# A change to a kernel

A Trainium2 kernel in raw Bass. Each change is traced through the code before it is run; then its result is given, and at the end why.

## The inputs

From the reference program:

~~~python
kernel_name = 'mk_vit_tower_cls_d1_tok_img1024_r4_e984e3'
~~~

The reference program's inputs, by name, type and shape:

~~~text
x: float32 [32, 3, 96, 96]
cls_tok: float32 [1, 1, 256]
L0_tok_W: float32 [256, 768]
L0_tok_b: float32 [256]
L0_tok_class_token: float32 [1, 1, 256]
L0_tok_pos_embedding: float32 [1, 37, 256]
L0_attn_wq_lat: float32 [256, 64]
L0_attn_wk_lat: float32 [256, 64]
L0_attn_wv_lat: float32 [256, 64]
L0_attn_wq_heads: float32 [64, 256]
L0_attn_wk_heads: float32 [64, 256]
L0_attn_wv_heads: float32 [64, 256]
L0_attn_w_proj: float32 [256, 256]
L0_attn_b_proj: float32 [256]
L0_ffn_Win: float32 [256, 64]
L0_ffn_bin_: float32 [64]
L0_ffn_W1: float32 [64, 16]
L0_ffn_b1: float32 [64, 16]
L0_ffn_W2: float32 [64, 16]
L0_ffn_b2: float32 [64]
L0_ffn_Wout: float32 [64, 256]
L0_ffn_bout: float32 [256]
~~~

## The kernel

This version passes the check below. Parts that the changes do not touch are left out, as marked.

~~~python
from contextlib import ExitStack
import concourse.bass as bass
from concourse import mybir
F32 = mybir.dt.float32
BF16 = mybir.dt.bfloat16
ALU = mybir.AluOpType
ACT = mybir.ActivationFunctionType
AX_X = mybir.AxisListType.X
IMAGES = 32
PATCH = 16
GRID = 6
NP = GRID * GRID
T = NP + 2
D = 256
DC = D // 128
# ... lines 16 to 19 left out
HD = D // HEADS
STRIPS = HEADS // 2
# ... lines 22 to 27 stand in the diff
HALF = QT // 2
S3 = 3
CH = [(0, 3), (3, 3), (6, 2)]
# ... lines 31 to 33 left out
def build(nc, xT, wT, posT, tokb, clsT, pos0T, wq_lat, wk_lat, wv_lat, wq_heads, wk_heads, wv_heads,
          w_proj, b_proj, Win, bin_, W1, b1, W2, b2, Wout, bout, ident_c, causal_c, parity_c, block_c, out):
    with ExitStack() as ctx:
        def sb(name, shape, dt=F32):
            return ctx.enter_context(nc.sbuf_tensor(name, shape, dt))
        def ps(name, shape):
            return ctx.enter_context(nc.psum_tensor(name, shape, F32))
        def sem(name):
            return ctx.enter_context(nc.semaphore(name))
        ident = sb("ident", [128, 128])
# ... lines 44 to 53 left out
        wlat = sb("wlat", [128, DC, 3 * LAT])
# ... lines 55 to 61 stand in the diff
        fb1 = sb("fb1", [128, INNER])
        fw2 = sb("fw2", [128, INNER])
        fb2 = sb("fb2", [128, 1])
        neg_b1 = sb("neg_b1", [128, INNER])
# ... lines 66 to 78 stand in the diff
        xn = sb("xn", [HALF, 2, D])
        xnT = sb("xnT", [128, DC, QT])
        lat_qk = sb("lat_qk", [128, QT])
        lat_v = sb("lat_v", [LAT, QB, S3, T])
        Qm = sb("Qm", [128, DC, QB, 2, T])
        Kt = sb("Kt", [128, DC, QB, T])
        Vc = sb("Vc", [S3 * T, QB, D])
        Vbd = sb("Vbd", [S3 * T, QB, STRIPS, 2, VW])
        smax = sb("smax", [HALF, ROWS, QB * DC])
        P = sb("P", [HALF, QB, STRIPS, T])
        PT = sb("PT", [S3 * T, QB, len(CH), 2 * T])
# ... lines 90 to 98 stand in the diff
        xn2 = sb("xn2", [HALF, 2, D])
        xn2T = sb("xn2T", [128, DC, QT])
        s = sb("s", [128, HALF])
# ... lines 102 to 133 stand in the diff
        lat_done, lat_kept = sem("lat_done"), sem("lat_kept")
        V_done, V_copied, V_kept = sem("V_done"), sem("V_copied"), sem("V_kept")
        Q_done, Q_kept = sem("Q_done"), sem("Q_kept")
        K_done, K_kept = sem("K_done"), sem("K_kept")
        S_done, max_done, sub_done, exp_done = sem("S_done"), sem("max_done"), sem("sub_done"), sem("exp_done")
# ... lines 139 to 160 stand in the diff
            sp.dma_start(w_tok[:], wT).then_inc(w_tok_in, 16)
            sp.dma_start(posb[:], posT).then_inc(setup_in, 16)
            sp.dma_start(tok_bias[:], tokb).then_inc(setup_in, 16)
            sp.dma_start(cls2[:], clsT).then_inc(setup_in, 16)
# ... lines 165 to 185 stand in the diff
                rows = slice(64 * t, 64 * t + 64)
                pool.dma_start(wout[rows, :], Wout).then_inc(ffn_in, 16)
                pool.dma_start(fbin[rows, :], bin_.rearrange("(m a) -> m a", a=1)).then_inc(ffn_in, 16)
                pool.dma_start(fw1[rows, :], W1).then_inc(ffn_in, 16)
# ... lines 190 to 197 stand in the diff
            pool.wait_ge(heads_in, 16 * 7)
            for b in range(QB):
                pool.tensor_copy(Vbd[:, b, :, :, HD], block[:].unsqueeze(2).to_broadcast([S3 * T, STRIPS, 2]))\
                    .then_inc(set_pool, 1)
            pool.wait_ge(ffn_in, 16 * 14)
# ... lines 203 to 214 stand in the diff
                for i in range(2):
                    pool.wait_ge(V_copied, 2 * q + i + 1)
                    for b in (2 * i, 2 * i + 1):
                        last = pool.tensor_tensor(
                            Vbd[:, b, :, :, 0:HD], Vc[:, b, :].rearrange("p (s a d) -> p s a d", s=STRIPS, a=2),
# ... lines 220 to 247 stand in the diff
            act.dma_start(causal[:], causal_c).then_inc(heads_in, 16)
# ... lines 249 to 253 left out
            act.dma_start(wqk_heads[LAT:128, :], wk_heads).then_inc(heads_in, 16)
# ... lines 255 to 281 stand in the diff
                                   scale=parity[:, a:a + 1]).then_inc(Q_kept, 1)
                act.wait_ge(K_done, q + 1)
                act.activation(Kt[:].rearrange("p c b t -> p (c b t)"), k_ps, ACT.Copy).then_inc(K_kept, 1)
            def exponentials(q):
                for r in range(ROWS):
                    act.wait_ge(sub_done, ROWS * q + r + 1)
# ... lines 288 to 294 stand in the diff
                    act.activation(PT[:, 2 * i:2 * i + 2, :, :], PT_ps[i], ACT.Copy).then_inc(PT_kept, 1)
            def keep_yT(q):
                act.wait_ge(yT_done, q + 1)
                for u in range(2):
                    act.activation(yT[:].rearrange("p c (t u) n -> p c t u n", u=2)[:, :, :, u, :],
                                   yT_ps[u], ACT.Copy).then_inc(yT_kept, 1)
# ... lines 301 to 324 stand in the diff
            dve.memset(rsum[:], 1.0).then_inc(set_dve, 1)
            dve.wait_ge(setup_in, 16 * 4)
            for c in range(DC):
                dve.tensor_scalar(posb[:, c, :], posb[:, c, :], tok_bias[:, c:c + 1], None, ALU.add).then_inc(set_dve, 1)
            for b in range(QB):
                dve.tensor_copy(hT[:, :, b, 0], cls2[:, :, 0]).then_inc(set_dve, 1)
                dve.tensor_tensor(hT[:, :, b, 1], cls2[:, :, 1], pos0[:], ALU.add).then_inc(set_dve, 1)
            dve.wait_ge(heads_in, 16 * 7)
            dve.tensor_copy(ident_bf[:], ident[0:HALF, 0:HALF]).then_inc(set_dve, 1)
            dve.tensor_copy(causal_bf[:], causal[:].unsqueeze(1).to_broadcast([HALF, QB * DC, T])).then_inc(set_dve, 1)
            dve.wait_ge(psum_clear, 1)
# ... lines 336 to 379 stand in the diff
                    for u in range(2):
# ... lines 381 to 387 stand in the diff
                    dve.tensor_tensor(y[:, t, :].rearrange("p (s a d) -> p s a d", s=STRIPS, a=2),
# ... lines 389 to 450 stand in the diff
        @blk.tensor
        def _(pe):
            mm = pe.matmul
            pe.wait_ge(heads_in, 16 * 7)
# ... lines 455 to 464 stand in the diff
                                  start=(k == 0), stop=(k == KC - 1))
# ... lines 466 to 477 stand in the diff
                        last = pe.transpose(xnT_ps[:, c, t * HALF:(t + 1) * HALF], xn[:, t, c * 128:(c + 1) * 128],
                                            ident[0:HALF, 0:HALF])
# ... lines 480 to 486 stand in the diff
                    last = mm(lv_ps.rearrange("p b t -> p (b t)"), wlat[:, c, 2 * LAT:3 * LAT], xnT[:, c, :],
                              start=(c == 0), stop=(c == DC - 1))
# ... lines 489 to 502 stand in the diff
                last.then_inc(Q_done, 1)
                for c in range(DC):
                    last = mm(k_ps[:, c * QT:(c + 1) * QT], wqk_heads[LAT:128, c * 128:(c + 1) * 128],
                              lat_qk[LAT:128, :], start=True, stop=True)
                last.then_inc(K_done, 1)
# ... lines 508 to 514 stand in the diff
                for n in range(QB * DC):
                    b, c = divmod(n, DC)
                    for r in range(ROWS):
                        strip = slice(32 * r, 32 * r + 32)
                        last = mm(scores[:, r, n, :], Qm[strip, c, b, :, :].rearrange("p a t -> p (a t)"),
                                  Kt[strip, c, b, :], start=False, stop=(n == QB * DC - 1), skip_group_check=True)
                        if n == QB * DC - 1:
# ... lines 522 to 530 stand in the diff
                            last = pe.transpose(PT_ps[i][0:n * T, b, j, :],
# ... lines 532 to 541 stand in the diff
                        for a in range(2):
                            for u in range(2):
                                b = 2 * t + u
                                last = mm(y_ps[t][64 * u:64 * u + T, s0:s0 + n, a, :],
                                          PT[0:n * T, b, j, a * T:(a + 1) * T], Vbd[0:n * T, b, s0:s0 + n, a, :],
                                          start=True, stop=True)
                    last.then_inc(y_done, 1)
            def y_transposes(q):
                pe.wait_ge(y_made, 2 * q + 2)
                pe.nop(nofuse=True)
                for t in range(2):
                    for c in range(DC):
                        for u in range(2):
# ... lines 555 to 624 stand in the diff
    from concourse.bass_utils import run_bass_kernel_spmd as run
    a = {k: np.ascontiguousarray(v) for k, v in inputs.items()}
    def halves(v):
        return v.reshape(DC, 128, -1).transpose(1, 0, 2)
    x = a["x"].reshape(NQ, QB, 3, GRID, PATCH, GRID, PATCH).transpose(0, 2, 4, 6, 1, 3, 5)
    x = x.reshape(NQ, KC, 128, QB * NP).transpose(0, 2, 1, 3).reshape(NQ, 128, KC * QB * NP)
    key, row = np.arange(T), np.arange(HALF) % T
    arrays = {
# ... lines 633 to 635 left out
        "tokb": halves(a["L0_tok_b"][:, None])[:, :, 0],
        "clsT": halves(np.concatenate([a["cls_tok"][0], a["L0_tok_class_token"][0]]).T),
        "pos0T": halves(a["L0_tok_pos_embedding"][0, :1].T)[:, :, 0],
    }
    for name in ("wq_lat", "wk_lat", "wv_lat", "wq_heads", "wk_heads", "wv_heads", "w_proj", "b_proj"):
# ... lines 641 to 646 stand in the diff
    arrays["block_c"] = (np.arange(S3 * T)[:, None] // T == np.arange(STRIPS)[None, :] % S3).astype(np.float32)
    nc = bacc.Bacc("TRN2", target_bir_lowering=False, num_devices=1)
    feed, aps = {}, []
    for name, v in arrays.items():
# ... lines 651 to 657 stand in the diff
~~~

## The check

Each version is built for the chip and then run in the instruction-level simulator with its race detector on. The run must end, and the outputs must be finite and agree with the reference within bounds. A version can fail by a data race, a semaphore race, a deadlock, NaN or inf, wrong values, a read of memory that it has not written, or a refusal by the build. The simulator fills memory that was never written with NaN and refuses most reads of bytes that still belong to an earlier tile.

## Change 1, to the kernel above

~~~diff
--- before.py
+++ after.py
@@ -22,6 +22,7 @@
 ROWS = 4
 M = 64
 INNER = 16
+ACT_INNER = 10
 QB = 4
 NQ = IMAGES // QB
 QT = QB * T
@@ -55,7 +56,7 @@
         wqk_heads = sb("wqk_heads", [128, D])
         wvh = sb("wvh", [LAT, D])
         wproj = sb("wproj", [128, DC, D])
-        bproj = sb("bproj", [HALF, D])
+        bproj = sb("bproj", [128, DC])
         win = sb("win", [128, DC, M])
         fbin = sb("fbin", [128, 1])
         fw1 = sb("fw1", [128, INNER])
@@ -66,13 +67,12 @@
         w2b1 = sb("w2b1", [128, INNER])
         gconst = sb("gconst", [128, 2])
         wout = sb("wout", [128, D])
-        boutb = sb("boutb", [HALF, D])
+        boutb = sb("boutb", [128, DC])
         minus_half = sb("minus_half", [HALF, 2])
         x_sb = sb("x_sb", [128, KC, QB * NP])
         hT = sb("hT", [128, DC, QB, T])
-        h = sb("h", [HALF, 2, D])
-        hb = sb("hb", [HALF, 2, D])
-        stats1 = sb("stats1", [HALF, 2, 6])
+        h_bias = sb("h_bias", [128, NQ, DC, QT])
+        st1 = sb("st1", [HALF, 2, 6])
         mv1 = sb("mv1", [HALF, 2, 2])
         ve1 = sb("ve1", [HALF, 2])
         rstd1 = sb("rstd1", [HALF, 2])
@@ -90,9 +90,9 @@
         rsum = sb("rsum", [64 + T, 2, STRIPS * 2])
         y = sb("y", [64 + T, 2, D])
         yT = sb("yT", [128, DC, QB, T])
-        h2 = sb("h2", [HALF, 2, D])
-        h2b = sb("h2b", [HALF, 2, D])
-        stats2 = sb("stats2", [HALF, 2, 6])
+        h2T = sb("h2T", [128, DC, QT])
+        h2_bias = sb("h2_bias", [128, NQ, DC, QT])
+        st2 = sb("st2", [HALF, 2, 6])
         mv2 = sb("mv2", [HALF, 2, 2])
         ve2 = sb("ve2", [HALF, 2])
         rstd2 = sb("rstd2", [HALF, 2])
@@ -102,32 +102,33 @@
         hid = sb("hid", [128, INNER, HALF])
         hidw = sb("hidw", [128, INNER + 1, HALF])
         g = sb("g", [128, HALF])
-        o = sb("o", [HALF, 2, D])
+        o = sb("o", [128, DC, 2, HALF])
         bank = ps("bank", [128, 8, 512])
         scores = bank[0:HALF, 0:ROWS, 0:QB * DC * T].rearrange("p r (n k) -> p r n k", k=T)
-        q_ps = bank[:, 0, 0:DC * QT]
-        k_ps = bank[:, 1, 0:DC * QT]
-        v_ps = [bank[0:S3 * T, 2 + i, :].rearrange("p (b d) -> p b d", b=2) for i in range(2)]
         hT_ps = bank[:, 4, 0:DC * QB * NP].rearrange("p (c n) -> p c n", c=DC)
-        PT_ps = [bank[0:S3 * T, 5 + i, 0:2 * len(CH) * 2 * T].rearrange("p (b j n) -> p b j n", b=2, j=len(CH))
+        xn2T_ps = bank[:, 5, 0:DC * QT].rearrange("p (c n) -> p c n", c=DC)
+        o_ps = [bank[:, 6 + t, 0:DC * HALF].rearrange("p (c n) -> p c n", c=DC) for t in range(2)]
+        PT_ps = [bank[0:S3 * T, i, 0:2 * len(CH) * 2 * T].rearrange("p (b j n) -> p b j n", b=2, j=len(CH))
                  for i in range(2)]
-        h_ps = bank[0:HALF, 7, :].rearrange("p (t d) -> p t d", t=2)
+        h_ps = bank[0:HALF, 2, :].rearrange("p (t d) -> p t d", t=2)
+        s_ps = bank[:, 3, 0:HALF]
         y_ps = [bank[0:64 + T, 4 + t, 0:STRIPS * 2 * VW].rearrange("p (s a v) -> p s a v", s=STRIPS, a=2)
                 for t in range(2)]
-        xnT_ps = bank[:, 6, 0:DC * QT].rearrange("p (c n) -> p c n", c=DC)
+        v_ps = [bank[0:S3 * T, 6 + i, :].rearrange("p (b d) -> p b d", b=2) for i in range(2)]
+        yT_ps = [bank[:, u, 0:DC * 2 * T].rearrange("p (c t n) -> p c t n", c=DC, t=2) for u in range(2)]
+        xnT_ps = bank[:, 3, 0:DC * QT].rearrange("p (c n) -> p c n", c=DC)
+        q_ps = bank[:, 4, 0:DC * QT]
+        k_ps = bank[:, 5, 0:DC * QT]
+        proj_ps = bank[:, 6, 0:DC * QT].rearrange("p (c n) -> p c n", c=DC)
         lqk_ps = bank[:, 7, 0:QT]
         lv_ps = bank[0:LAT, 7, QT:2 * QT].rearrange("p (b t) -> p b t", b=QB)
-        yT_ps = [bank[:, 4 + u, 0:DC * 2 * T].rearrange("p (c t n) -> p c t n", c=DC, t=2) for u in range(2)]
-        o_ps = [bank[0:HALF, 6 + t, 0:D] for t in range(2)]
-        proj_ps = bank[0:HALF, 4, :].rearrange("p (t d) -> p t d", t=2)
-        xn2T_ps = bank[:, 5, 0:DC * QT].rearrange("p (c n) -> p c n", c=DC)
-        s_ps = bank[:, 6, 0:HALF]
+        h2_ps = bank[0:HALF, 5, :].rearrange("p (t d) -> p t d", t=2)
         w_tok_in, setup_in, heads_in, proj_in, ffn_in = (
             sem("w_tok_in"), sem("setup_in"), sem("heads_in"), sem("proj_in"), sem("ffn_in"))
         x_in = sem("x_in")
         psum_clear, set_dve, set_pool = sem("psum_clear"), sem("set_dve"), sem("set_pool")
         hT_done, hT_kept = sem("hT_done"), sem("hT_kept")
-        h_done, h_kept = sem("h_done"), sem("h_kept")
+        h_done = sem("h_done")
         st1_done, mv1_done, ve1_done, rstd1_done, xn_made = (
             sem("st1_done"), sem("mv1_done"), sem("ve1_done"), sem("rstd1_done"), sem("xn_made"))
         xnT_done, xnT_kept = sem("xnT_done"), sem("xnT_kept")
@@ -139,22 +140,27 @@
         PT_done, PT_kept = sem("PT_done"), sem("PT_kept")
         y_done, rsum_done, y_made = sem("y_done"), sem("rsum_done"), sem("y_made")
         yT_done, yT_kept = sem("yT_done"), sem("yT_kept")
-        proj_done, h2_made = sem("proj_done"), sem("h2_made")
-        hb_made, h2b_made = sem("hb_made"), sem("h2b_made")
+        proj_done, h2T_made, h2_done = sem("proj_done"), sem("h2T_made"), sem("h2_done")
+        h_bias_made, h2_bias_made = sem("h_bias_made"), sem("h2_bias_made")
         st2_done, mv2_done, ve2_done, rstd2_done, xn2_made = (
             sem("st2_done"), sem("mv2_done"), sem("ve2_done"), sem("rstd2_done"), sem("xn2_made"))
         xn2T_done, xn2T_kept = sem("xn2T_done"), sem("xn2T_kept")
         s_done, s_kept = sem("s_done"), sem("s_kept")
-        hid_made, hidw_made, g_made = sem("hid_made"), sem("hidw_made"), sem("g_made")
+        act_hid, dve_hid = sem("act_hid"), sem("dve_hid")
+        hidw_made, g_made = sem("hidw_made"), sem("g_made")
         o_done, o_made, o_out = sem("o_done"), sem("o_made"), sem("o_out")
+        o_free = sem("o_free")
         x_v = xT.rearrange("q p n -> q p n")
-        out_v = out.rearrange("(q i) t d -> q (i t) d", i=QB).rearrange("q (a r) d -> q r a d", a=2)
         blk = ctx.enter_context(nc.Block())
+        def again(n):
+            return not isinstance(n, int) or n >= 1
         def steps(eng, step):
-            step(0, first=True)
-            with eng.Fori(1, NQ - 1) as i:
-                step(i)
-            step(NQ - 1, last=True)
+            step(0, lambda n: 0 <= n < NQ)
+            step(1, lambda n: 0 <= n < NQ)
+            with eng.Fori(2, NQ - 2) as q:
+                step(q, lambda n: True)
+            step(NQ - 2, lambda n: 0 <= n < NQ)
+            step(NQ - 1, lambda n: 0 <= n < NQ)
         @blk.sync
         def _(sp):
             sp.dma_start(x_sb[:].rearrange("p k n -> p (k n)"), x_v[0]).then_inc(x_in, 16)
@@ -165,21 +171,26 @@
             sp.dma_start(pos0[:], pos0T).then_inc(setup_in, 16)
             sp.dma_start(wproj[:], w_proj.rearrange("(c p) n -> p c n", p=128)).then_inc(proj_in, 16)
             sp.dma_start(win[:], Win.rearrange("(c p) n -> p c n", p=128)).then_inc(proj_in, 16)
+            sp.sem_inc(o_free, 1)
             def load(q):
                 sp.wait_ge(hT_done, q)
                 sp.dma_start(x_sb[:].rearrange("p k n -> p (k n)"),
                              x_v[bass.ds(q, 1)].rearrange("a p n -> (a p) n")).then_inc(x_in, 16)
             def store(q):
                 sp.wait_ge(o_made, q + 1)
-                sp.dma_start(out_v[bass.ds(q, 1)].rearrange("a r t d -> (a r) t d"), o[:]).then_inc(o_out, 16)
-            def step(i, first=False, last=False):
-                if not last:
-                    load(i + 1)
-                if not first:
-                    store(i - 1)
+                sp.dma_start(out[bass.ds(q, 1)].rearrange("a p n -> (a p) n"),
+                             o[:].rearrange("p c t n -> p (c t n)")).then_inc(o_out, 16)
+                sp.wait_ge(o_out, 16 * (q + 1))
+                sp.sem_inc(o_free, 1)
+            def step(q, have):
+                if have(q + 2):
+                    load(q + 2)
+                if have(q - 2):
+                    store(q - 2)
+            load(1)
             steps(sp, step)
+            store(NQ - 2)
             store(NQ - 1)
-            sp.wait_ge(o_out, 16 * NQ)
         @blk.gpsimd
         def _(pool):
             for t in range(2):
@@ -190,8 +201,8 @@
                 pool.dma_start(fb1[rows, :], b1).then_inc(ffn_in, 16)
                 pool.dma_start(fw2[rows, :], W2).then_inc(ffn_in, 16)
                 pool.dma_start(fb2[rows, :], b2.rearrange("(m a) -> m a", a=1)).then_inc(ffn_in, 16)
-            pool.dma_start(bproj[:], b_proj.rearrange("(a n) -> a n", a=1).broadcast_to([HALF, D])).then_inc(ffn_in, 16)
-            pool.dma_start(boutb[:], bout.rearrange("(a n) -> a n", a=1).broadcast_to([HALF, D])).then_inc(ffn_in, 16)
+            pool.dma_start(bproj[:], b_proj).then_inc(ffn_in, 16)
+            pool.dma_start(boutb[:], bout).then_inc(ffn_in, 16)
             pool.memset(minus_half[:], -0.5).then_inc(set_pool, 1)
             pool.memset(Vbd[:], 0.0).then_inc(set_pool, 1)
             pool.wait_ge(set_pool, 2)
@@ -203,12 +214,18 @@
             def rstd(ve, r, ready, done, n):
                 pool.wait_ge(ready, n + 1)
                 pool.tensor_tensor(r[:], ve[:], minus_half[:], ALU.pow).then_inc(done, 1)
-            def weigh_hidden(q):
-                pool.wait_ge(hid_made, q + 1)
-                if not isinstance(q, int) or q >= 1:
-                    pool.wait_ge(g_made, q)
-                pool.tensor_tensor(hidw[:, 0:INNER, :], hid[:],
-                                   fw2[:].unsqueeze(2).to_broadcast([128, INNER, HALF]), ALU.mult).then_inc(hidw_made, 1)
+            def weigh_hidden(q, part):
+                rows = slice(0, INNER // 2) if part == 0 else slice(INNER // 2, INNER)
+                if part == 0:
+                    pool.wait_ge(act_hid, 2 * q + 1)
+                    if again(q):
+                        pool.wait_ge(g_made, q)
+                else:
+                    pool.wait_ge(act_hid, 2 * q + 2)
+                    pool.wait_ge(dve_hid, q + 1)
+                n = INNER // 2
+                pool.tensor_tensor(hidw[:, rows, :], hid[:, rows, :],
+                                   fw2[:, rows].unsqueeze(2).to_broadcast([128, n, HALF]), ALU.mult).then_inc(hidw_made, 1)
             def spread_v(q, first_quad=False):
                 if not first_quad:
                     pool.wait_ge(y_done, 2 * q)
@@ -220,28 +237,34 @@
                             block[:].unsqueeze(2).unsqueeze(3).to_broadcast([S3 * T, STRIPS, 2, HD]), ALU.mult)
                 last.then_inc(V_kept, 1)
             def add_bproj(q):
-                pool.wait_ge(h_kept, q + 1)
-                pool.tensor_tensor(hb[:], h[:], bproj[:].unsqueeze(1).to_broadcast([HALF, 2, D]), ALU.add).then_inc(hb_made, 1)
-            rstd(ve1, rstd1, ve1_done, rstd1_done, 0)
+                pool.wait_ge(hT_kept, q + 1)
+                pool.tensor_tensor(h_bias[:, bass.ds(q, 1), :, :].rearrange("p a c n -> p (a c) n"),
+                                   hT[:].rearrange("p c b t -> p c (b t)"),
+                                   bproj[:].unsqueeze(2).to_broadcast([128, DC, QT]), ALU.add).then_inc(h_bias_made, 1)
+            def add_bout(q):
+                pool.wait_ge(h2T_made, q + 1)
+                pool.tensor_tensor(h2_bias[:, bass.ds(q, 1), :, :].rearrange("p a c n -> p (a c) n"), h2T[:],
+                                   boutb[:].unsqueeze(2).to_broadcast([128, DC, QT]), ALU.add).then_inc(h2_bias_made, 1)
+            def norm1(q):
+                rstd(ve1, rstd1, ve1_done, rstd1_done, q)
+                add_bproj(q)
+            norm1(0)
             spread_v(0, first_quad=True)
-            add_bproj(0)
-            def step(i, first=False, last=False):
-                if not last:
-                    rstd(ve1, rstd1, ve1_done, rstd1_done, i + 1)
-                if not first:
-                    weigh_hidden(i - 1)
-                if not last:
-                    spread_v(i + 1)
-                rstd(ve2, rstd2, ve2_done, rstd2_done, i)
-                pool.wait_ge(h2_made, i + 1)
-                if not last:
-                    add_bproj(i + 1)
-                if not first:
-                    pool.wait_ge(o_made, i)
-                pool.tensor_tensor(h2b[:], h2[:], boutb[:].unsqueeze(1).to_broadcast([HALF, 2, D]), ALU.add)\
-                    .then_inc(h2b_made, 1)
+            norm1(1)
+            def step(q, have):
+                if have(q + 2):
+                    norm1(q + 2)
+                if have(q - 1):
+                    weigh_hidden(q - 1, 0)
+                if have(q + 1):
+                    spread_v(q + 1)
+                if have(q - 1):
+                    weigh_hidden(q - 1, 1)
+                rstd(ve2, rstd2, ve2_done, rstd2_done, q)
+                add_bout(q)
             steps(pool, step)
-            weigh_hidden(NQ - 1)
+            weigh_hidden(NQ - 1, 0)
+            weigh_hidden(NQ - 1, 1)
         @blk.scalar
         def _(act):
             act.dma_start(ident[:], ident_c).then_inc(heads_in, 16)
@@ -255,27 +278,25 @@
             act.dma_start(wvh[:], wv_heads).then_inc(heads_in, 16)
             act.wait_ge(heads_in, 16 * 7)
             act.wait_ge(psum_clear, 1)
-            def keep_h(q):
-                act.wait_ge(h_done, q + 1)
-                if not isinstance(q, int) or q >= 1:
-                    act.wait_ge(hb_made, q)
-                    act.wait_ge(xn_made, 2 * q)
-                act.activation(h[:], h_ps, ACT.Copy).then_inc(h_kept, 1)
             def keep_xnT(q):
                 act.wait_ge(xnT_done, q + 1)
                 act.activation(xnT[:], xnT_ps, ACT.Copy).then_inc(xnT_kept, 1)
             def keep_lat(q):
                 act.wait_ge(lat_done, q + 1)
+                if again(q):
+                    act.wait_ge(K_done, q)
                 act.activation(lat_qk[:], lqk_ps, ACT.Copy).then_inc(lat_kept, 1)
                 act.activation(lat_v[:], lv_ps.unsqueeze(2).to_broadcast([LAT, QB, S3, T]), ACT.Copy).then_inc(lat_kept, 1)
             def copy_v(q):
-                if not isinstance(q, int) or q >= 1:
+                if again(q):
                     act.wait_ge(V_kept, q)
                 for i in range(2):
                     act.wait_ge(V_done, 2 * q + i + 1)
                     act.activation(Vc[:, 2 * i:2 * i + 2, :], v_ps[i], ACT.Copy).then_inc(V_copied, 1)
             def keep_qk(q):
                 act.wait_ge(Q_done, q + 1)
+                if again(q):
+                    act.wait_ge(S_done, ROWS * q)
                 for a in range(2):
                     act.activation(Qm[:, :, :, a, :].rearrange("p c b t -> p (c b) t"),
                                    q_ps.rearrange("p (n t) -> p n t", t=T), ACT.Copy,
@@ -288,7 +309,7 @@
                     Pr = P[:].rearrange("p b (c r) k -> p b c r k", r=ROWS)[:, :, :, r, :]
                     act.activation(Pr, Pr, ACT.Exp, scale=SCALE).then_inc(exp_done, 1)
             def keep_PT(q):
-                if not isinstance(q, int) or q >= 1:
+                if again(q):
                     act.wait_ge(y_done, 2 * q)
                 for i in range(2):
                     act.wait_ge(PT_done, 2 * q + i + 1)
@@ -301,24 +322,44 @@
             def keep_xn2T(q):
                 act.wait_ge(xn2T_done, q + 1)
                 act.activation(xn2T[:], xn2T_ps, ACT.Copy).then_inc(xn2T_kept, 1)
-            keep_h(0)
+            def hidden(q, part):
+                if part == 0:
+                    act.wait_ge(s_kept, q + 1)
+                    if again(q):
+                        act.wait_ge(hidw_made, 2 * q)
+                for k in range(ACT_INNER // 2 * part, ACT_INNER // 2 * (part + 1)):
+                    last = act.activation(hid[:, k, :], s[:], ACT.Relu, bias=fb1[:, k:k + 1],
+                                          scale=fw1[:, k:k + 1])
+                last.then_inc(act_hid, 1)
             keep_xnT(0)
             keep_lat(0)
             copy_v(0)
             keep_qk(0)
-            def step(i, first=False, last=False):
-                exponentials(i)
-                keep_PT(i)
-                if not last:
-                    keep_h(i + 1)
-                    keep_xnT(i + 1)
-                    keep_lat(i + 1)
-                keep_yT(i)
-                if not last:
-                    copy_v(i + 1)
-                    keep_qk(i + 1)
-                keep_xn2T(i)
+            keep_xnT(1)
+            keep_lat(1)
+            act.wait_ge(ffn_in, 16 * 14)
+            def step(q, have):
+                exponentials(q)
+                if have(q - 1):
+                    keep_xn2T(q - 1)
+                keep_PT(q)
+                if have(q - 1):
+                    hidden(q - 1, 0)
+                if have(q + 1):
+                    copy_v(q + 1)
+                keep_yT(q)
+                if have(q + 2):
+                    keep_xnT(q + 2)
+                if have(q + 1):
+                    keep_qk(q + 1)
+                if have(q - 1):
+                    hidden(q - 1, 1)
+                if have(q + 2):
+                    keep_lat(q + 2)
             steps(act, step)
+            keep_xn2T(NQ - 1)
+            hidden(NQ - 1, 0)
+            hidden(NQ - 1, 1)
         @blk.vector
         def _(dve):
             dve.memset(bank[:], 0.0).then_inc(psum_clear, 1)
@@ -336,44 +377,57 @@
             dve.wait_ge(set_dve, 3 + 2 * QB + 2)
             def keep_hT(q):
                 dve.wait_ge(hT_done, q + 1)
-                if not isinstance(q, int) or q >= 1:
+                if again(q):
                     dve.wait_ge(h_done, q)
-                dve.tensor_tensor(hT[:].rearrange("p c b t -> p c b t")[:, 0, :, 2:T],
+                    dve.wait_ge(h_bias_made, q)
+                dve.tensor_tensor(hT[:, 0, :, 2:T],
                                   hT_ps[:, 0, :].rearrange("p (b n) -> p b n", b=QB),
                                   posb[:, 0, :].unsqueeze(1).to_broadcast([128, QB, NP]), ALU.add)
                 dve.tensor_tensor(hT[:, 1, :, 2:T],
                                   hT_ps[:, 1, :].rearrange("p (b n) -> p b n", b=QB),
                                   posb[:, 1, :].unsqueeze(1).to_broadcast([128, QB, NP]), ALU.add).then_inc(hT_kept, 1)
-            def norm(src, stats, mv, ve, r, dst, st_done, mv_done, ve_done, r_done, made, n, kept, free):
-                dve.wait_ge(kept, n + 1)
-                for t in range(2):
-                    dve.bn_stats(stats[:, t, :], src[:, t, :]).then_inc(st_done, 1)
+            def stats(src, st, mv, ve, st_done, mv_done, ve_done, n, ready):
+                dve.wait_ge(ready, n + 1)
+                for t in range(2):
+                    dve.bn_stats(st[:, t, :], src[:, t, :]).then_inc(st_done, 1)
                 dve.wait_ge(st_done, 2 * n + 2)
                 dve.nop(nofuse=True)
                 for t in range(2):
-                    dve.bn_aggr(mv[:, t, :], stats[:, t, :]).then_inc(mv_done, 1)
+                    dve.bn_aggr(mv[:, t, :], st[:, t, :]).then_inc(mv_done, 1)
                 dve.wait_ge(mv_done, 2 * n + 2)
                 dve.tensor_scalar(ve[:], mv[:, :, 1], EPS, None, ALU.add).then_inc(ve_done, 1)
+            def normalize(src, mv, r, dst, r_done, made, n, free):
                 dve.wait_ge(r_done, n + 1)
-                if not isinstance(n, int) or n >= 1:
+                if again(n):
                     dve.wait_ge(free, n)
                 for t in range(2):
                     dve.tensor_scalar(dst[:, t, :], src[:, t, :], mv[:, t, 0:1], r[:, t:t + 1],
                                       ALU.subtract, ALU.mult).then_inc(made, 1)
-            def norm1(q):
-                norm(h, stats1, mv1, ve1, rstd1, xn, st1_done, mv1_done, ve1_done, rstd1_done, xn_made, q, h_kept, xnT_done)
+            def stats1(q):
+                stats(h_ps, st1, mv1, ve1, st1_done, mv1_done, ve1_done, q, h_done)
+            def normalize1(q):
+                normalize(h_ps, mv1, rstd1, xn, rstd1_done, xn_made, q, xnT_done)
+            def stats2(q):
+                stats(h2_ps, st2, mv2, ve2, st2_done, mv2_done, ve2_done, q, h2_done)
+            def normalize2(q):
+                normalize(h2_ps, mv2, rstd2, xn2, rstd2_done, xn2_made, q, xn2T_done)
             def softmax(q):
-                if not isinstance(q, int) or q >= 1:
+                if again(q):
                     dve.wait_ge(PT_done, 2 * q)
-                for r in range(ROWS):
+                def row_max(r):
                     dve.wait_ge(S_done, ROWS * q + r + 1)
                     dve.tensor_reduce(smax[:, r, :], scores[:, r, :, :], AX_X, ALU.max).then_inc(max_done, 1)
-                for r in range(ROWS):
+                def subtract(r):
                     dve.wait_ge(max_done, ROWS * q + r + 1)
                     dve.tensor_tensor(P[:].rearrange("p b (c r) k -> p b c r k", r=ROWS)[:, :, :, r, :],
                                       scores[:, r, :, :].rearrange("p (b c) k -> p b c k", b=QB),
                                       smax[:, r, :].rearrange("p (b c) -> p b c", b=QB).unsqueeze(3)
                                       .to_broadcast([HALF, QB, DC, T]), ALU.subtract).then_inc(sub_done, 1)
+                row_max(0)
+                for r in range(1, ROWS):
+                    row_max(r)
+                    subtract(r - 1)
+                subtract(ROWS - 1)
             def weighted_values(q):
                 for t in range(2):
                     dve.wait_ge(y_done, 2 * q + t + 1)
@@ -381,7 +435,7 @@
                         rows = slice(64 * u, 64 * u + T)
                         last = dve.reciprocal(rsum[rows, t, :].rearrange("p (s a) -> p s a", a=2), y_ps[t][rows, :, :, HD])
                     last.then_inc(rsum_done, 1)
-                if not isinstance(q, int) or q >= 1:
+                if again(q):
                     dve.wait_ge(yT_done, q)
                 for t in range(2):
                     dve.wait_ge(rsum_done, 2 * q + t + 1)
@@ -389,62 +443,77 @@
                                       y_ps[t][:, :, :, 0:HD],
                                       rsum[:, t, :].rearrange("p (s a) -> p s a", a=2).unsqueeze(3)
                                       .to_broadcast([64 + T, STRIPS, 2, HD]), ALU.mult).then_inc(y_made, 1)
-            def residual_norm2(q):
+            def residual2(q):
                 dve.wait_ge(proj_done, q + 1)
-                dve.wait_ge(hb_made, q + 1)
-                if not isinstance(q, int) or q >= 1:
-                    dve.wait_ge(h2b_made, q)
-                dve.tensor_tensor(h2[:], proj_ps, hb[:], ALU.add).then_inc(h2_made, 1)
-                norm(h2, stats2, mv2, ve2, rstd2, xn2, st2_done, mv2_done, ve2_done, rstd2_done, xn2_made, q,
-                     h2_made, xn2T_done)
+                dve.wait_ge(h_bias_made, q + 1)
+                if again(q):
+                    dve.wait_ge(h2_done, q)
+                    dve.wait_ge(h2_bias_made, q)
+                dve.tensor_tensor(h2T[:], proj_ps, h_bias[:, bass.ds(q, 1), :, :].rearrange("p a c n -> p (a c) n"),
+                                  ALU.add).then_inc(h2T_made, 1)
+            def keep_s(q):
+                dve.wait_ge(s_done, q + 1)
+                if again(q):
+                    dve.wait_ge(hidw_made, 2 * q)
+                dve.tensor_scalar(s[:], s_ps, fbin[:, 0:1], None, ALU.add).then_inc(s_kept, 1)
             def hidden(q):
-                dve.wait_ge(s_done, q + 1)
-                dve.tensor_scalar(s[:], s_ps, fbin[:, 0:1], None, ALU.add).then_inc(s_kept, 1)
                 dve.wait_ge(s_kept, q + 1)
-                if not isinstance(q, int) or q >= 1:
-                    dve.wait_ge(hidw_made, q)
-                for k in range(INNER):
+                for k in range(ACT_INNER, INNER):
                     last = dve.tensor_scalar(hid[:, k, :], s[:], fw1[:, k:k + 1], neg_b1[:, k:k + 1], ALU.mult, ALU.max)
-                last.then_inc(hid_made, 1)
+                last.then_inc(dve_hid, 1)
             def sum_hidden(q):
-                dve.wait_ge(hidw_made, q + 1)
-                if not isinstance(q, int) or q >= 1:
+                dve.wait_ge(hidw_made, 2 * q + 2)
+                if again(q):
                     dve.wait_ge(o_done, q)
                 dve.tensor_reduce(g[:], hidw[:].rearrange("p k n -> p n k"), AX_X, ALU.add).then_inc(g_made, 1)
             def result(q):
                 dve.wait_ge(o_done, q + 1)
-                dve.wait_ge(h2b_made, q + 1)
-                if not isinstance(q, int) or q >= 1:
-                    dve.wait_ge(o_out, 16 * q)
-                for t in range(2):
-                    last = dve.tensor_tensor(o[:, t, :], o_ps[t], h2b[:, t, :], ALU.add)
+                dve.wait_ge(h2_bias_made, q + 1)
+                dve.wait_ge(o_free, q + 1)
+                for t in range(2):
+                    last = dve.tensor_tensor(
+                        o[:, :, t, :], o_ps[t],
+                        h2_bias[:, bass.ds(q, 1), :, t * HALF:(t + 1) * HALF].rearrange("p a c n -> p (a c) n"), ALU.add)
                 last.then_inc(o_made, 1)
-            keep_hT(0)
+            def norm1(q):
+                keep_hT(q)
+                stats1(q)
+                normalize1(q)
             norm1(0)
+            norm1(1)
             dve.wait_ge(ffn_in, 16 * 14)
             dve.tensor_scalar(neg_b1[:], fb1[:], -1.0, None, ALU.mult).then_inc(set_dve, 1)
             dve.tensor_tensor(w2b1[:], fw2[:], fb1[:], ALU.mult).then_inc(set_dve, 1)
             dve.wait_ge(set_dve, 3 + 2 * QB + 4)
-            dve.tensor_reduce(gconst[:, 0:1], w2b1[:], AX_X, ALU.add).then_inc(set_dve, 1)
+            dve.tensor_reduce(gconst[:, 0:1], w2b1[:, ACT_INNER:], AX_X, ALU.add).then_inc(set_dve, 1)
             dve.wait_ge(set_dve, 3 + 2 * QB + 5)
             dve.tensor_tensor(gconst[:, 1:2], gconst[:, 0:1], fb2[:], ALU.add).then_inc(set_dve, 1)
             dve.wait_ge(set_dve, 3 + 2 * QB + 6)
             dve.tensor_copy(hidw[:, INNER, :], gconst[:, 1:2].to_broadcast([128, HALF])).then_inc(set_dve, 1)
             dve.wait_ge(set_dve, 3 + 2 * QB + 7)
-            def step(i, first=False, last=False):
-                softmax(i)
-                if not last:
-                    keep_hT(i + 1)
-                if not first:
-                    hidden(i - 1)
-                if not last:
-                    norm1(i + 1)
-                weighted_values(i)
-                if not first:
-                    sum_hidden(i - 1)
-                    result(i - 1)
-                residual_norm2(i)
+            def step(q, have):
+                softmax(q)
+                if have(q + 2):
+                    keep_hT(q + 2)
+                if have(q - 2):
+                    result(q - 2)
+                if have(q - 1):
+                    keep_s(q - 1)
+                if have(q + 2):
+                    stats1(q + 2)
+                weighted_values(q)
+                if have(q + 2):
+                    normalize1(q + 2)
+                if have(q - 1):
+                    hidden(q - 1)
+                residual2(q)
+                stats2(q)
+                if have(q - 1):
+                    sum_hidden(q - 1)
+                normalize2(q)
             steps(dve, step)
+            result(NQ - 2)
+            keep_s(NQ - 1)
             hidden(NQ - 1)
             sum_hidden(NQ - 1)
             result(NQ - 1)
@@ -455,10 +524,10 @@
             pe.wait_ge(w_tok_in, 16 * 4)
             pe.wait_ge(psum_clear, 1)
             pe.wait_ge(set_dve, 3 + 2 * QB + 2)
-            def patches(q):
+            def patches(q, first=False):
                 pe.wait_ge(x_in, 16 * (q + 1))
-                if not isinstance(q, int) or q >= 2:
-                    pe.wait_ge(h2_made, q - 1)
+                if not first:
+                    pe.wait_ge(Q_kept, 2 * (q - 1))
                 for c in range(DC):
                     for k in range(KC):
                         last = mm(hT_ps[:, c, :], w_tok[:, k, c * 128:(c + 1) * 128], x_sb[:, k, :],
@@ -466,12 +535,16 @@
                 last.then_inc(hT_done, 1)
             def token_major(q):
                 pe.wait_ge(hT_kept, q + 1)
+                if again(q):
+                    pe.wait_ge(xn_made, 2 * q)
                 for t in range(2):
                     for c in range(DC):
                         last = pe.transpose(h_ps[:, t, c * 128:(c + 1) * 128],
                                             hT[:, c, 2 * t:2 * t + 2, :].rearrange("p b t -> p (b t)"), ident[:])
                 last.then_inc(h_done, 1)
             def xn_transposes(q):
+                if not isinstance(q, int) or q >= 3:
+                    pe.wait_ge(s_kept, q - 2)
                 for t in range(2):
                     pe.wait_ge(xn_made, 2 * q + t + 1)
                     for c in range(DC):
@@ -480,7 +553,8 @@
                 last.then_inc(xnT_done, 1)
             def latents(q):
                 pe.wait_ge(xnT_kept, q + 1)
-                pe.wait_ge(h_kept, q + 1)
+                if again(q):
+                    pe.wait_ge(V_copied, 2 * q)
                 for c in range(DC):
                     mm(lqk_ps, wlat[:, c, 0:2 * LAT], xnT[:, c, :], start=(c == 0), stop=(c == DC - 1))
                 for c in range(DC):
@@ -489,14 +563,16 @@
                 last.then_inc(lat_done, 1)
             def values(q):
                 pe.wait_ge(lat_kept, 2 * q + 2)
-                if not isinstance(q, int) or q >= 1:
-                    pe.wait_ge(sub_done, ROWS * q)
+                if not isinstance(q, int) or q >= 3:
+                    pe.wait_ge(o_made, q - 2)
                 for i in range(2):
                     for b in range(2):
                         last = mm(v_ps[i][:, b, :], lat_v[:, 2 * i + b, :, :].rearrange("p s t -> p (s t)"), wvh[:],
                                   start=True, stop=True)
                     last.then_inc(V_done, 1)
             def queries_keys(q):
+                if again(q):
+                    pe.wait_ge(y_made, 2 * q)
                 for c in range(DC):
                     last = mm(q_ps[:, c * QT:(c + 1) * QT], wqk_heads[0:LAT, c * 128:(c + 1) * 128],
                               lat_qk[0:LAT, :], start=True, stop=True)
@@ -508,7 +584,12 @@
             def all_scores(q):
                 pe.wait_ge(Q_kept, 2 * q + 2)
                 pe.wait_ge(K_kept, q + 1)
-                pe.wait_ge(V_copied, 2 * q + 2)
+                if again(q):
+                    pe.wait_ge(yT_kept, 2 * q)
+                if not isinstance(q, int) or q + 1 < NQ:
+                    pe.wait_ge(xnT_kept, q + 2)
+                else:
+                    pe.wait_ge(s_kept, q - 1)
                 for r in range(ROWS):
                     mm(scores[:, r, :, :].rearrange("p n k -> p (n k)"), ident_bf[:],
                        causal_bf[:].rearrange("p n k -> p (n k)"), start=True, stop=False, skip_group_check=True)
@@ -522,9 +603,6 @@
                             last.then_inc(S_done, 1)
             def p_transposes(q):
                 pe.wait_ge(exp_done, ROWS * (q + 1))
-                if not isinstance(q, int) or q >= 1:
-                    pe.wait_ge(xn2T_kept, q)
-                    pe.wait_ge(s_kept, q)
                 for i in range(2):
                     for b in range(2):
                         for j, (s0, n) in enumerate(CH):
@@ -532,10 +610,12 @@
                                                 P[:, 2 * i + b, s0:s0 + n, :].rearrange("p s k -> p (s k)"),
                                                 ident[0:HALF, 0:HALF])
                     last.then_inc(PT_done, 1)
-            def attend(q):
+            def attend(q, has_h, has_xn2):
                 pe.wait_ge(V_kept, q + 1)
-                if not isinstance(q, int) or q < NQ - 1:
-                    pe.wait_ge(hT_kept, q + 2)
+                if has_h:
+                    pe.wait_ge(hT_kept, q + 3)
+                if has_xn2:
+                    pe.wait_ge(xn2T_kept, q)
                 for t in range(2):
                     pe.wait_ge(PT_kept, 2 * q + 2)
                     for j, (s0, n) in enumerate(CH):
@@ -555,70 +635,97 @@
                             last = pe.transpose(yT_ps[u][:, c, t, :], y[64 * u:64 * u + T, t, c * 128:(c + 1) * 128],
                                                 ident[64 * u:64 * u + T, 64 * u:64 * u + T])
                 last.then_inc(yT_done, 1)
-            def project(q):
+            def project(q, has_v):
                 pe.wait_ge(yT_kept, 2 * q + 2)
-                if isinstance(q, int) and q == 0:
-                    pe.wait_ge(proj_in, 16 * 2)
-                    pe.wait_ge(ffn_in, 16 * 14)
+                if has_v:
+                    pe.wait_ge(V_copied, 2 * q + 4)
+                elif isinstance(q, int):
+                    pe.wait_ge(o_made, q - 1)
+                for c in range(DC):
+                    for k in range(DC):
+                        last = mm(proj_ps[:, c, :], wproj[:, k, c * 128:(c + 1) * 128],
+                                  yT[:, k, :, :].rearrange("p b t -> p (b t)"), start=(k == 0), stop=(k == DC - 1))
+                last.then_inc(proj_done, 1)
+            def h2_transposes(q, has_k):
+                pe.wait_ge(h2T_made, q + 1)
+                if has_k:
+                    pe.wait_ge(K_kept, q + 2)
                 for t in range(2):
                     for c in range(DC):
-                        last = mm(proj_ps[:, t, :], yT[:, c, 2 * t:2 * t + 2, :].rearrange("p b t -> p (b t)"),
-                                  wproj[:, c, :], start=(c == 0), stop=(c == DC - 1))
-                last.then_inc(proj_done, 1)
+                        last = pe.transpose(h2_ps[:, t, c * 128:(c + 1) * 128], h2T[:, c, t * HALF:(t + 1) * HALF], ident[:])
+                last.then_inc(h2_done, 1)
             def xn2_transposes(q):
-                for t in range(2):
-                    pe.wait_ge(xn2_made, 2 * q + t + 1)
+                pe.wait_ge(xn2_made, 2 * q + 2)
+                for t in range(2):
                     for c in range(DC):
                         last = pe.transpose(xn2T_ps[:, c, t * HALF:(t + 1) * HALF], xn2[:, t, c * 128:(c + 1) * 128],
                                             ident[0:HALF, 0:HALF])
                 last.then_inc(xn2T_done, 1)
             def ffn_in_product(q):
                 pe.wait_ge(xn2T_kept, q + 1)
-                if not isinstance(q, int) or q >= 1:
-                    pe.wait_ge(o_made, q)
                 for c in range(DC):
                     for t in range(2):
                         last = mm(s_ps[64 * t:64 * t + M, :], win[:, c, :], xn2T[:, c, t * HALF:(t + 1) * HALF],
                                   start=(c == 0), stop=(c == DC - 1))
                 last.then_inc(s_done, 1)
-            def ffn_out_product(q, last_quad=False):
+            def ffn_out_product(q, has_lat, has_proj):
                 pe.wait_ge(g_made, q + 1)
-                if last_quad:
-                    pe.wait_ge(s_kept, q + 1)
-                for t in range(2):
-                    last = mm(o_ps[t], g[64 * t:64 * t + M, :], wout[64 * t:64 * t + M, :], start=True, stop=True)
+                if has_proj:
+                    pe.wait_ge(h2T_made, q + 2)
+                if has_lat:
+                    pe.wait_ge(lat_kept, 2 * q + 8)
+                for t in range(2):
+                    for c in range(DC):
+                        last = mm(o_ps[t][:, c, :], wout[64 * t:64 * t + M, c * 128:(c + 1) * 128],
+                                  g[64 * t:64 * t + M, :], start=True, stop=True)
                 last.then_inc(o_done, 1)
-            patches(0)
+            patches(0, first=True)
             token_major(0)
             xn_transposes(0)
             latents(0)
+            pe.wait_ge(hT_kept, 1)
+            patches(1, first=True)
             values(0)
+            token_major(1)
+            pe.wait_ge(hT_kept, 2)
             queries_keys(0)
+            xn_transposes(1)
+            latents(1)
             all_scores(0)
-            def step(i, first=False, last=False):
-                if not last:
-                    patches(i + 1)
-                p_transposes(i)
-                if not last:
-                    token_major(i + 1)
-                attend(i)
-                if not last:
-                    xn_transposes(i + 1)
-                    latents(i + 1)
-                y_transposes(i)
-                if not last:
-                    values(i + 1)
-                if not first:
-                    ffn_out_product(i - 1)
-                if not last:
-                    queries_keys(i + 1)
-                project(i)
-                if not last:
-                    all_scores(i + 1)
-                xn2_transposes(i)
-                ffn_in_product(i)
+            pe.wait_ge(proj_in, 16 * 2)
+            pe.wait_ge(ffn_in, 16 * 14)
+            def step(q, have):
+                if have(q + 2):
+                    patches(q + 2)
+                if have(q - 1):
+                    xn2_transposes(q - 1)
+                if have(q - 2):
+                    ffn_out_product(q - 2, has_lat=have(q + 1), has_proj=True)
+                p_transposes(q)
+                if have(q + 2):
+                    token_major(q + 2)
+                if have(q - 1):
+                    ffn_in_product(q - 1)
+                attend(q, has_h=have(q + 2), has_xn2=have(q - 1))
+                if have(q + 1):
+                    values(q + 1)
+                y_transposes(q)
+                if have(q + 2):
+                    xn_transposes(q + 2)
+                if have(q + 1):
+                    queries_keys(q + 1)
+                project(q, has_v=have(q + 1))
+                if have(q + 2):
+                    latents(q + 2)
+                h2_transposes(q, has_k=have(q + 1))
+                if have(q + 1):
+                    all_scores(q + 1)
             steps(pe, step)
-            ffn_out_product(NQ - 1, last_quad=True)
+            xn2_transposes(NQ - 1)
+            ffn_out_product(NQ - 2, has_lat=False, has_proj=True)
+            ffn_in_product(NQ - 1)
+            pe.wait_ge(o_made, NQ - 1)
+            ffn_out_product(NQ - 1, has_lat=False, has_proj=False)
 def kernel(**inputs):
     import numpy as np
     import concourse.bacc as bacc
@@ -641,6 +748,8 @@
         arrays[name] = a["L0_attn_" + name]
     for name in ("Win", "bin_", "W1", "b1", "W2", "b2", "Wout", "bout"):
         arrays[name] = a["L0_ffn_" + name]
+    for name in ("b_proj", "bout"):
+        arrays[name] = halves(arrays[name][:, None])[:, :, 0]
     arrays["ident_c"] = np.eye(128, dtype=np.float32)
     arrays["causal_c"] = np.where(key[None, :] > row[:, None], np.float32(-1e30), np.float32(0))
     arrays["parity_c"] = (np.arange(128)[:, None] // HD % 2 == np.arange(2)[None, :]).astype(np.float32)
@@ -651,7 +760,8 @@
         v = np.ascontiguousarray(v)
         feed["in_" + name] = v
         aps.append(nc.dram_tensor("in_" + name, v.shape, F32, kind="ExternalInput").ap())
-    out = nc.dram_tensor("out", (IMAGES, T, D), F32, kind="ExternalOutput").ap()
+    out = nc.dram_tensor("out", (NQ, 128, DC * QT), F32, kind="ExternalOutput").ap()
     build(nc, *aps, out)
     r = run(nc, [feed], core_ids=[0])
-    return r.results[0]["out"]
+    o = r.results[0]["out"].reshape(NQ, 128, DC, QB, T).transpose(0, 3, 4, 2, 1)
+    return np.ascontiguousarray(o.reshape(IMAGES, T, D))
~~~

### Trace

1. Hunks in the diff's order.
 - Constants: `ACT_INNER = 10` beside `INNER = 16`.
 - Buffers: `bproj` and `boutb` become [128, DC]. `h`, `hb`, `h2`, `h2b` go. `h_bias`, `h2_bias` [128, NQ, DC, QT], `h2T` and a transposed `o` arrive.
 - PSUM: PT and yT in banks 0-1, h in 2, xnT and s in 3, hT/q/y0 in 4, xn2T/k/y1/h2 in 5, o/v/proj in 6, o/v/latents in 7.
 - Semaphores: `hid_made` is split into `act_hid` and `dve_hid`; `o_free`, `h2_done`, `h2T_made` and two bias semaphores are new.
 - `steps`: two peeled trips, a loop over 2..5, two peeled trips.
 - Sync: load two quads ahead, store two behind, `o_free` handshake.
 - Pool: `weigh_hidden` in two parts, `add_bproj`, `add_bout`.
 - ACT: `hidden(q, part)`. DVE: stats and normalize split, `keep_s`, `hidden` for k from 10.
 - PE: new order and waits. Host: bias and output layout.

2. Sizes: QT = 4*38 = 152, HALF = 76, NQ = 8. Each bias store takes 8*2*152*4 = 9728 B per partition. The removed [76, 2, 256] buffers held 2048 B each, so growth is about 10 KB; the sum cannot be formed from the printed lines. All PSUM views stay within 512 columns (largest: h, h2, v at 512).

3. Host layout: `halves(b[:, None])[:, :, 0]` gives (128, 2), matching `bproj`. `o` is stored as p, c, (t n), and the final transpose (0, 3, 4, 2, 1) places feature c*128+p last. This agrees.

4. Bank 4 around the loop. `patches(q+2)` waits `Q_kept >= 2*(q+1)`, so `q_ps` of quad q has been read. `attend(q)` waits `hT_kept >= q+3`. `queries_keys(q+1)` waits `y_made >= 2*(q+1)`. In the prelude, `pe.wait_ge(hT_kept, 2)` stands before `queries_keys(0)`. Each reuse is covered.

5. Bank 5: `h2_transposes(q)` waits `K_kept >= q+2`; `xn2_transposes(q-1)` waits `xn2_made >= 2q`, after normalize2's reads; `attend` waits `xn2T_kept >= q`. Covered.

6. Banks 6 and 7: `ffn_out_product(q-2)` waits `h2T_made >= q` and `lat_kept >= 2q+4`, exactly quads 0..q+1. `values(q+1)` waits `o_made >= q-1`, which is `result(q-2)`. `project(q)` waits `V_copied >= 2q+4`. On step 7 `has_v` is false and `o_made >= 6` serves. At the tail, `o_made >= 7` precedes the last product. Nothing is open here.

7. Banks 0-3: `all_scores(q)` waits `yT_kept >= 2q` and `xnT_kept >= q+2`; the latter implies xn was made, so `h_ps` was read. For q = 7 the wait is `s_kept >= 6`, quad 5's s, the latest written in bank 3. `p_transposes` follows `exp_done`, hence every subtract. `start=True` clears bits for the bank and written quadrants, as the Trainium skill's PSUM page states. The proj groups run one after another, so a later clear hurts no open sum.

8. Can a cycle arise? In step q the DVE goes keep_hT(q+2), result(q-2), keep_s(q-1), stats1(q+2), weighted_values(q), normalize1(q+2). PE supplies hT_done, o_done, h_done, s_done and y_done in an order the DVE can follow. ACT's `keep_xn2T(q-1)` needs only work issued before `ffn_in_product(q-1)`. Pool's `rstd` for q+2 needs `ve1_done`, made before `y_done` is required. `o_free` starts at 1 and reaches q+1 after store(q-1), so `result(q)` can go. No cycle appears.

9. Now the split hidden layer. ACT writes with
 `for k in range(ACT_INNER // 2 * part, ACT_INNER // 2 * (part + 1))`:
 part 0 writes k = 0..4 and takes `act_hid` to 2q+1; part 1 writes k = 5..9 and takes it to 2q+2. DVE writes k = 10..15 and increments `dve_hid`.

10. Pool reads with `rows = slice(0, INNER // 2) if part == 0`, which is 0..7, after `pool.wait_ge(act_hid, 2 * q + 1)` and, for q >= 1, `g_made >= q`. Does that cover rows 5, 6 and 7? At q = 0 the wait is `act_hid >= 1`, met when ACT has written rows 0..4 only. The halves differ: 5 rows on the writer, 8 on the reader.

11. Might another line place part 1 before this read? In ACT's step 1 the order is `hidden(0, 0)`, `copy_v(2)`, `keep_yT(1)`, `keep_xnT(3)`, `keep_qk(2)`, then `hidden(0, 1)`. Pool's step 1 runs `norm1(3)`, then `weigh_hidden(0, 0)`. `norm1(3)` waits on `ve1_done` and `hT_kept`, both DVE events from `keep_hT(3)` and `stats1(3)`, before `weighted_values(1)`. `keep_yT(1)` needs y transposes after `weighted_values(1)`, and `keep_xnT(3)` needs normalization after Pool's rstd. Nothing Pool waited for includes `hidden(0, 1)`.

12. Who else writes `hid[:, 5:8]` first? No printed line does: there is no memset of `hid`, DVE's range begins at 10, and quad 0 is the first use. So Pool's first weigh reads three rows per partition (3*76 elements) that have never been written. Only part 1's rows 8..15 of `hidw` are written afterwards, so nothing replaces rows 5..7 before `sum_hidden(0)`.

13. On later quads the same read takes the previous quad's rows 5..7, and it is unordered against ACT's part 1 writes: a race as well. The second half is sound: rows 8..15 wait `act_hid >= 2q+2` and `dve_hid >= q+1`.

14. Remaining: `s` is rewritten only after `hidw_made >= 2q`, so all readers are done. `gconst` sums `w2b1[:, 10:]`, matching the DVE rows that use max(w1*s, -b1); the ACT rows include their bias in Relu. `h2T` is rewritten after `h2_done` and `h2_bias_made`.

15. Ranking: the earliest event is Pool's `weigh_hidden(0, 0)` reading never-written rows 5..7 of `hid`. The unordered ACT write to the same rows comes later. The version is forecast to fail at that unwritten read; it could also be reported as a race.

Verdict before the run: it reads memory that it has not written, or goes out of bounds (chance of passing: 3 in 100).

### Result

The version read memory that it had not written, or went out of bounds.

~~~text
RuntimeError: Attempt to read data for sbuf tensor hid (id: 64) accessed memory that's partially uninitialized
~~~

## Trying a fix

Steps 10 to 12 found this fault. The message's `hid` (id 64) is "partially uninitialized" because Pool's first part reads rows 0 to 7 after `act_hid >= 1`, which covers rows 0 to 4. Splitting Pool's rows at `ACT_INNER // 2` matches the writer and leaves ACT's schedule unchanged.

~~~diff
--- before.py
+++ after.py
@@ -216,5 +216,5 @@
                 pool.tensor_tensor(r[:], ve[:], minus_half[:], ALU.pow).then_inc(done, 1)
             def weigh_hidden(q, part):
-                rows = slice(0, INNER // 2) if part == 0 else slice(INNER // 2, INNER)
+                rows = slice(0, ACT_INNER // 2) if part == 0 else slice(ACT_INNER // 2, INNER)
                 if part == 0:
                     pool.wait_ge(act_hid, 2 * q + 1)
@@ -224,5 +224,5 @@
                     pool.wait_ge(act_hid, 2 * q + 2)
                     pool.wait_ge(dve_hid, q + 1)
-                n = INNER // 2
+                n = rows.stop - rows.start
                 pool.tensor_tensor(hidw[:, rows, :], hid[:, rows, :],
                                    fw2[:, rows].unsqueeze(2).to_broadcast([128, n, HALF]), ALU.mult).then_inc(hidw_made, 1)
~~~

Part 0 now reads 5 rows, all counted by `act_hid >= 2q+1`; part 1 reads the other 11 after both writers. Together they still fill 16 rows of `hidw`, and the broadcast count follows the slice. No semaphore count or buffer size changes. The remaining risk is a second fault in the new PSUM reuse or dynamic loop that the early stop hid; the printed waits appear to cover those orders. Chance of passing: 87 in 100.

The patched version passed the check.

The run confirms that the unwritten read of `hid` is gone and that no second fault stops this check; the patched version was not run on a chip. The patch cures the fault. It keeps the two-part hand-over and the ACT and DVE shares, and adds no wait; Pool's parts become 5 and 11 rows instead of 8 and 8. ACT's range is another place to mend: rows 0..7, then 8 and 9.

## Why change 1 failed

The deciding rule comes from the code: a semaphore count covers only the rows written before its increment, so a reader that nothing else orders after the other rows may take no more than those. Before the change, one `hid_made` increment followed all `INNER` rows, and Pool waited for it before it read any of them.

A chip would be harmed too (not run). The Trainium skill's architecture page says the engines are independent and synchronize only through semaphores. Nothing holds Pool for rows 5..7, so it could weigh leftover bytes on quad 0 and the previous quad's rows later.

The trace in hindsight. The forecast before the run was right: it named the unwritten read first. Steps 10, 11 and 12 decided it, and they hold.

The first run settles the unwritten read in `hid`. The patched version supports the closings of bank reuse and deadlock in steps 4 to 8, since it keeps those lines and passed. The race named in step 13 has the same cause and was not reported by itself, since the run stopped at the unwritten read. It is absent from the patched version, where part 1 reads rows 5..15 after `act_hid >= 2q+2` and `dve_hid >= q+1`. Step 2 left the space sum open because of left-out lines; the patched version was built and run, so it fits.

To carry over. When one stage's work is split into parts with a count per part, compute the index range behind each count on the writer and the range each reader takes after waiting for it. Here the writer halved `ACT_INNER` and the reader halved `INNER`.
